# A change to a kernel

A Trainium2 kernel in raw Bass. Each change is traced through the code before it is run; then its result is given, and at the end why.

## The inputs

From the reference program:

~~~python
kernel_name = 'mk_conv_attn_hybrid_d4_conv_nhwc256_r4_d57b45'
~~~

The reference program's inputs, by name, type and shape:

~~~text
x: float32 [32, 16, 16, 64]
L0_conv_Wq: float32 [64, 64]
L0_conv_bq: float32 [64]
L0_conv_Wk: float32 [64, 64]
L0_conv_bk: float32 [64]
L0_conv_Wv: float32 [64, 64]
L0_conv_bv: float32 [64]
L0_conv_Wo: float32 [64, 64]
L0_conv_bo: float32 [64]
L0_conv_logit_scale: float32 [8, 1, 1]
L0_conv_cpb_w1: float32 [128, 2]
L0_conv_cpb_b1: float32 [128]
L0_conv_cpb_w2: float32 [8, 128]
L1_conv_Wr: float32 [64, 16]
L1_conv_br: float32 [16]
L1_conv_gamma: float32 [16]
L1_conv_beta: float32 [16]
L1_conv_mean: float32 [16]
L1_conv_var: float32 [16]
L1_conv_Ws: float32 [16, 144]
L1_conv_bs: float32 [144]
L1_conv_Wi: float32 [64, 64]
L1_conv_bi: float32 [64]
L2_attn_W_qkv: float32 [64, 192]
L2_attn_b_qkv: float32 [192]
L2_attn_W_out: float32 [64, 64]
L2_attn_b_out: float32 [64]
L2_ffn_Wr: float32 [64, 8]
L2_ffn_br: float32 [8]
L2_ffn_W1: float32 [8, 64, 128]
L2_ffn_b1: float32 [8, 128]
L2_ffn_W2: float32 [8, 128, 64]
L2_ffn_b2: float32 [8, 64]
L2_ffn_gamma: float32 [64]
L2_ffn_beta: float32 [64]
L3_attn_w_norm1: float32 [64]
L3_attn_w_qkv: float32 [64, 192]
L3_attn_w_out: float32 [64, 64]
L3_attn_b_out: float32 [64]
L3_attn_w_norm2: float32 [64]
L3_ffn_router_w: float32 [8, 64]
L3_ffn_w1: float32 [8, 682, 64]
L3_ffn_w2: float32 [8, 64, 682]
L3_ffn_w3: float32 [8, 682, 64]
~~~

## The kernel

This version passes the check below. Parts that the changes do not touch are left out, as marked.

~~~python
import concourse.bass as bass
from concourse import mybir
from contextlib import ExitStack
import numpy as np
F32, F16 = mybir.dt.float32, mybir.dt.float16
I32, U32 = mybir.dt.int32, mybir.dt.uint32
ALU = mybir.AluOpType
ACT = mybir.ActivationFunctionType
AX = mybir.AxisListType.X
B, HH, WW, C = 32, 16, 16, 64
HALF = B // 2
N = HH * WW
P = 2 * C
COLS = HALF * N
CHUNK = 512
NCH = COLS // CHUNK
WS, SS, HEADS, DH = 8, 4, 8, 8
WT = WS * WS
NWIN = N // WT
PAIRS = COLS // WT
HP = HEADS // 2
VW = 34
RR, KK, PH = 16, 9, HH + 2
E, FH = 8, 128
HB, NHB = 114, 6
TILES = COLS // 128
HID3 = HB * NHB
SLOTS = 512
SUB = SLOTS // 128
ROUND = 2
NT = (2 * COLS + E * (SLOTS - 1)) // SLOTS
MATS = ["ident", "mean", "centre", "pair", "head", "sum", "stack",
        "wq0", "wk0", "wv0", "wo0", "wi1", "wr1", "wq2t", "wk2t", "wv2", "wo2",
        "wq4", "wk4", "wv4", "wo4", "rt3", "rt5", "before", "iota", "half0", "half1"]
VECS = (["bq0", "bk0", "bv0", "bo0", "ls0", "bi1", "br1", "ga1", "be1", "mu1", "va1",
# ... lines 36 to 40 left out
M = {n: i for i, n in enumerate(MATS)}
V = {n: i for i, n in enumerate(VECS)}
STEPS = {
# ... lines 44 to 74 left out
PLACE = {}
# ... lines 76 to 80 left out
def network(nc, xw_d, xi_d, mats_d, vecs_d, feats_d, cw1_d, wmask_d, taps_d, wexp_d,
            w1l2_d, w2l2_d, w1l3_d, w3l3_d, w2l3_d, out_d, slots_d, results_d):
    with ExitStack() as ctx:
        def sb(name, shape):
            return ctx.enter_context(nc.sbuf_tensor(name, shape, F32))
        sems = {}
        def S(step):
            name = PLACE.get(step, (step, 0))[0]
            if name not in sems:
                sems[name] = nc.alloc_semaphore(name)
            return sems[name]
        def when(step, n):
            return S(step), PLACE.get(step, (step, 0))[1] + n
        X = sb("X", [P, COLS])
        A = sb("A", [P, COLS])
        T1 = sb("T1", [P, COLS])
        T2 = sb("T2", [P, COLS])
# ... lines 98 to 100 left out
        KVS = sb("KVS", [P, HALF, 128])
        KSS = sb("KSS", [P, HALF, 128])
# ... lines 103 to 105 left out
        expert2 = ctx.enter_context(nc.sbuf_tensor("expert2", [1, HALF], I32))
        index = ctx.enter_context(nc.sbuf_tensor("index", [P, 2, 2 * TILES], U32))
        ident16 = ctx.enter_context(nc.sbuf_tensor("ident16", [P, 128], F16))
        expert = ctx.enter_context(nc.sbuf_tensor("expert", [1, 2 * NT // ROUND], I32))
        rows = sb("rows", [P, 2, 128])
        mats = sb("mats", [P, len(MATS), 128])
        vecs = sb("vecs", [P, len(VECS)])
        small = sb("small", [P, 1024])
        bank = [ctx.enter_context(nc.psum_tensor(f"bank{i}", [P, CHUNK], F32)) for i in range(NCH)]
        def mat(name):
            return mats[:, M[name], :]
        def vec(name, n=1):
            return vecs[:, V[name]:V[name] + n]
        def ch(t, c, p0=0, p1=P):
            return t[p0:p1, c * CHUNK:(c + 1) * CHUNK]
        VX = big[:, 0:PAIRS * HP * VW].rearrange("p (n w) -> p n w", w=VW)
# ... lines 122 to 127 left out
        PAD = big[:, 0:HALF * PH * PH].rearrange("p (b r c) -> p b r c", b=HALF, r=PH)
# ... lines 129 to 143 left out
        QB = [stage[:, s * 128:(s + 1) * 128] for s in range(2)]
        OB = [stage[:, 256 + s * 128:256 + (s + 1) * 128] for s in range(2)]
        KX = [stage[:, 512 + s * 512:1024 + s * 512] for s in range(2)]
        SC = [stage[:, 1536 + s * 512:2048 + s * 512] for s in range(2)]
        PR = [stage[:, 2560 + s * 512:3072 + s * 512] for s in range(2)]
        PT = [stage[:, 3584 + s * 512:4096 + s * 512] for s in range(2)]
        PROD = [stage[:, s * 512:(s + 1) * 512] for s in range(4)]
        PROD_HI = [stage[:, 2048 + s * 256:2304 + s * 256].bitcast(F16) for s in range(4)]
        PROD_LO = [stage[:, 3072 + s * 256:3328 + s * 256].bitcast(F16) for s in range(4)]
# ... lines 153 to 185 left out
        def gn_vector(dve, t, src, src_sem, src_val):
# ... lines 187 to 202 left out
            dve.wait_ge(*when(t + "_grpc", 2))
            nc.vector.tensor_tensor(gvar, grp[:, 16:32], gsq, ALU.subtract).then_inc(S(t + "_var"), 1)
            dve.wait_ge(*when(t + "_rs", 1))
            for b in range(HALF):
                nc.vector.tensor_scalar(A3[:, b, :], src[:, b, :], grp[:, b:b + 1], grs[:, b:b + 1],
                                        ALU.subtract, ALU.mult).then_inc(S(t + "_norm"), 1)
        def gn_tensor(pe, t):
            pe.wait_ge(*when(t + "_gst", 2))
            nc.tensor.matmul(bank[0][:, 0:32], mat("pair"), gst, start=True, stop=True).then_inc(S(t + "_grp"), 1)
        def gn_scalar(act, t):
            act.wait_ge(*when(t + "_var", 1))
            nc.scalar.activation(gsd, gvar, ACT.Ln, bias=vec("eps5")).then_inc(S(t + "_sd"), 1)
            act.wait_ge(*when(t + "_sd", 1))
            nc.scalar.activation(grs, gsd, ACT.Exp, scale=-0.5).then_inc(S(t + "_rs"), 1)
        def ln_tensor(pe, t, src, ready, val, left=None, also=None):
            def var(c):
                pe.wait_ge(*when(t + "_sq", c + 1))
                if c >= 3:
                    pe.wait_ge(*when(t + "_ln", c - 2))
                else:
                    pe.wait_ge(*when(ready, left or val(4 + c)))
                nc.tensor.matmul(bank[4 + c % 3][:, :], mat("mean"), ch(T2, c), start=True, stop=True) \
                    .then_inc(S(t + "_var"), 1)
            for c in range(NCH):
                pe.wait_ge(*when(ready, val(c)))
                if c >= 4:
                    pe.wait_ge(*when(t, c - 3))
                nc.tensor.matmul(bank[c % 4][:, :], mat("centre"), ch(src, c), start=True, stop=True) \
                    .then_inc(S(t + "_cen"), 1)
                if c >= 1:
                    var(c - 1)
                if also and c >= 3:
                    also(c - 3)
            var(NCH - 1)
            if also:
                for c in range(NCH - 3, NCH):
                    also(c)
        def ln_scalar(act, t, eps):
            act.preload_act_table_set("natural_log_exp_and_others")
            def rstd(c):
                act.wait_ge(*when(t + "_var", c + 1))
                nc.scalar.activation(ch(T2, c), bank[4 + c % 3][:, :], ACT.Ln, bias=vec(eps)).then_inc(S(t + "_ln"), 1)
                act.wait_ge(*when(t + "_ln", c + 1))
                nc.scalar.activation(ch(T2, c), ch(T2, c), ACT.Exp, scale=-0.5).then_inc(S(t + "_rstd"), 1)
            for c in range(NCH):
                act.wait_ge(*when(t + "_cen", c + 1))
                nc.scalar.activation(ch(T2, c), bank[c % 4][:, :], ACT.Square).then_inc(S(t + "_sq"), 1)
                if c >= 1:
                    rstd(c - 1)
            rstd(NCH - 1)
        def ln_vector(dve, t, dst):
            for c in range(NCH):
                dve.wait_ge(*when(t + "_rstd", c + 1))
                nc.vector.tensor_tensor(ch(dst, c), bank[c % 4][:, :], ch(T2, c), ALU.mult).then_inc(S(t), 1)
        def rms_scalar(act, t, src, ready, eps):
            for c in range(NCH):
                act.wait_ge(*when(ready, c + 1))
                nc.scalar.activation(ch(T2, c), ch(src, c), ACT.Square).then_inc(S(t + "_sq"), 1)
            for c in range(NCH):
                act.wait_ge(*when(t + "_ms", c + 1))
                nc.scalar.activation(ch(T2, c), bank[c][:, :], ACT.Ln, bias=vec(eps)).then_inc(S(t + "_ln"), 1)
                act.wait_ge(*when(t + "_ln", c + 1))
                nc.scalar.activation(ch(T2, c), ch(T2, c), ACT.Exp, scale=-0.5).then_inc(S(t + "_rstd"), 1)
        def rms_tensor(pe, t):
            for c in range(NCH):
                pe.wait_ge(*when(t + "_sq", c + 1))
                nc.tensor.matmul(bank[c][:, :], mat("mean"), ch(T2, c), start=True, stop=True) \
                    .then_inc(S(t + "_ms"), 1)
        def steps(eng, f, last):
            for k in range(NWIN):
                f(k, k)
            with eng.Fori(1, HALF) as b:
                for w in range(NWIN):
                    f(b * NWIN + w, w)
            for k in range(PAIRS, PAIRS + last):
                f(k, k % NWIN)
        def at(k, lag):
            n = k - lag
            return n if not isinstance(k, int) or 0 <= n < PAIRS else None
        def reused(eng, name, n, per=1):
            if not isinstance(n, int) or n >= 2:
                eng.wait_ge(*when(name, (n - 1) * per))
        def steps2(eng, f, last):
            for k in range(2):
                f(k, k)
            with eng.Fori(1, HALF // 2) as b:
                for p in range(2):
                    f(b * 2 + p, p)
            for k in range(HALF, HALF + last):
                f(k, k % 2)
        def at2(k, lag):
            n = k - lag
            return n if not isinstance(k, int) or 0 <= n < HALF else None
        def steps3(eng, f):
            for r in range(ROUND):
                f(0, r)
            with eng.Fori(1, NT) as b:
                for r in range(ROUND):
                    f(b, r)
        def later(n, k):
            return not isinstance(n, int) or n >= k
        def low_parts(k):
            return ("tap_low_odd", k // KK * (KK // 2) + k % KK // 2 + 1) if k % KK % 2 else \
                ("tap_low_even", k // KK * (KK // 2 + 1) + k % KK // 2 + 1)
        route = sb("route", [HALF, 512])
        lg, lc, ld, wk, o1, o2 = (route[:, 16 * i:16 * i + 16] for i in range(6))
        lg3, wk3, o13, o23 = (v.rearrange("p (h e) -> p h e", e=E) for v in (lg, wk, o1, o2))
        s2a, s2b, s2f = route[:, 96:98], route[:, 98:100], route[:, 100:102]
        gdiag = route[:, 256:512]
        odiag = T3[0:HALF, 512:1024]
        kdiag = route[:, 160:224]
        hot2, hotx = T3[:, 1024:1536], T3[:, 1536:2048]
        XS2 = [T4[:, 2048 * h:2048 * h + 2048].bitcast(F16) for h in range(2)]
        lg5, wk5, o15, o25 = (ch(T1, i).rearrange("p (n e) -> p n e", e=E) for i in range(4))
        s5a, s5b, s5f = (T1[:, 2048 + 64 * i:2112 + 64 * i] for i in range(3))
        sel5, tot5, pre5a, pre5b, pos5, prod5 = (ch(T3, i) for i in range(6))
        nt5, end5, end5b, start5 = (T3[:, 3072 + 16 * i:3088 + 16 * i] for i in range(4))
        slot5 = T3[:, 3200:3328]
        cmp5 = T3[0:1, 3328:3328 + 2 * NT * E]
        exp5 = T3[0:1, 4000:4000 + 2 * NT]
        pack5 = cmp5[:, 0:2 * NT // ROUND]
        big16 = big[:, :].bitcast(F16)
        ups = big16[:, 0:E * 4 * HID3].rearrange("p (e v n) -> p e v n", e=E, v=4)
        downs = l2w[:, :].bitcast(F16)[0:HB, 0:E * NHB * 2 * C].rearrange("p (n) -> p n")
        w2v = downs.rearrange("p (e k v c) -> p e k v c", e=E, k=NHB, v=2)
        WS5 = [stage[:, HID3 * i:HID3 * i + HID3] for i in range(2)]
        zeros5 = stage[:, 2560:4608]
        rows5 = T2[:, :].bitcast(F16)
        rows5v = rows5.rearrange("p (j h v) -> p j h v", h=2, v=128)
        xtok = T4.rearrange("p (j h c) -> p j h c", h=2, c=C)
        G5 = [t.rearrange("p (j k c) -> p j k c", k=2, c=C) for t in (A[:, :], X[:, :])]
        s16 = stage[:, :].bitcast(F16)
        XS = [s16[:, SLOTS * i:SLOTS * i + SLOTS].rearrange("p (i v) -> p i v", v=128) for i in range(2)]
        XT = [s16[:, SLOTS * (2 + i):SLOTS * (3 + i)] for i in range(2)]
# ... lines 337 to 342 left out
        HID = [stage[:, 256 * i:256 * i + 256] for i in range(4)]
        HID_HI = [stage[:, 1024 + 128 * i:1152 + 128 * i].bitcast(F16) for i in range(4)]
        HID_LO = [stage[:, 1536 + 128 * i:1664 + 128 * i].bitcast(F16) for i in range(4)]
        MIX = [stage[:, 2048 + 256 * i:2304 + 256 * i] for i in range(2)]
        CAPACITY = float(-(-B * N * 5 // 4 // E))
        block = ctx.enter_context(nc.Block())
        @block.sync
        def _(sp):
            sp.dma_start(T2[0:2, :], feats_d).then_inc(S("loaded_feats"), 16)
            sp.dma_start(cw1, cw1_d).then_inc(S("loaded_feats"), 16)
            sp.dma_start(vecs[:, :], vecs_d).then_inc(S("loaded_vecs"), 16)
            sp.dma_start(T1[:, :], xw_d).then_inc(S("loaded_xw"), 16)
            sp.dma_start(mats[:, :, :], mats_d).then_inc(S("loaded_mats"), 16)
            sp.dma_start(wmask, wmask_d).then_inc(S("loaded_wmask"), 16)
            sp.wait_ge(*when("bm_low", NWIN))
# ... lines 358 to 367 left out
            for h in range(2):
                flat = slots_d[h].rearrange("(p a) v -> p (a v)", p=128)
                n = NT * SLOTS
                for i in range(4):
                    sp.dma_start(flat[:, i * n // 4:(i + 1) * n // 4],
                                 zeros5.bitcast(F16)[:, 0:n // 4]).then_inc(S("slots_zero"), 16)
            sp.wait_ge(*when("slots_zero", 128))
            for i in range(2 * E):
# ... lines 376 to 383 left out
            def load5(t, s, h):
                if later(t, 2):
                    sp.wait_ge(*when("turned5", t - 1))
                rows = slots_d[h][bass.ds((t - h * NT) * SLOTS, SLOTS), :]
                sp.dma_start(XS[s], rows.rearrange("(p i) v -> p i v", i=SUB)).then_inc(S(f"loaded_xs_{s}"), 16)
            def store5(t, s, h):
                sp.wait_ge(*when("y5", t + 1))
                rows = results_d[h][bass.ds((t - h * NT) * SLOTS, SLOTS), :]
                sp.dma_start(rows.rearrange("(p i) c -> p i c", i=SUB), Y5[s]).then_inc(S(f"stored_y_{s}"), 16)
# ... lines 393 to 419 left out
            sp.wait_ge(*when("stored", 16 * 2 * NCH))
        @block.gpsimd
        def _(pool):
            nc.gpsimd.memset(big[:, 0:PAIRS * HP * VW], 0.0).then_inc(S("vx_zero"), 1)
            pool.wait_ge(*when("loaded_mats", 16))
            nc.gpsimd.tensor_copy(wv16[:, 0, :], mat("wv0")).then_inc(S("wv_high"), 1)
            pool.wait_ge(*when("wv_high", 1))
            nc.gpsimd.tensor_tensor(wv16[:, 1, :], mat("wv0"), wv16[:, 0, :], ALU.subtract).then_inc(S("wv_low"), 1)
            for c in range(NCH):
                pool.wait_ge(*when("g0_norm", 2 * (c + 1)))
                nc.gpsimd.tensor_copy(ch(A16[0], c), ch(A, c)).then_inc(S("a16_high"), 1)
                pool.wait_ge(*when("a16_high", c + 1))
                nc.gpsimd.tensor_tensor(ch(A16[1], c), ch(A, c), ch(A16[0], c), ALU.subtract) \
                    .then_inc(S("a16_low"), 1)
            def stage_keys(k, w):
                n, s = at(k, 0), w % 2
                if n is None:
                    return
                pool.wait_ge(*when("q_norm", (NCH if not isinstance(n, int) else n // NWIN // 2 + 1)))
                pool.wait_ge(*when("k_norm", (NCH if not isinstance(n, int) else n // NWIN // 2 + 1)))
                reused(pool, "l0_scores", n)
                nc.gpsimd.tensor_tensor(QB[s].rearrange("p (h q) -> p h q", h=2),
                                        T1[:, bass.ds(n * WT, WT)].unsqueeze(1).broadcast_to([P, 2, WT]),
                                        vec("half0", 2).unsqueeze(2).broadcast_to([P, 2, WT]),
                                        ALU.mult).then_inc(S("l0_staged"), 1)
                nc.gpsimd.tensor_tensor(KX[s].rearrange("p (h k) -> p h k", h=HEADS),
                                        T2[:, bass.ds(n * WT, WT)].unsqueeze(1).broadcast_to([P, HEADS, WT]),
                                        hmask.unsqueeze(2).broadcast_to([P, HEADS, WT]),
                                        ALU.mult).then_inc(S("l0_staged"), 1)
            pool.wait_ge(*when("hmask", 1))
            steps(pool, stage_keys, 0)
            pool.wait_ge(*when("l0_pv", PAIRS))
            nc.gpsimd.memset(big[:, 0:HALF * PH * PH], 0.0).then_inc(S("pad_zero"), 1)
            pool.wait_ge(*when("loaded_taps", 32))
            nc.gpsimd.tensor_copy(wexp16[:, :, 0, :], wexp).then_inc(S("taps16"), 1)
            nc.gpsimd.tensor_copy(taps16, taps).then_inc(S("taps16"), 1)
            pool.wait_ge(*when("taps16", 2))
            nc.gpsimd.tensor_tensor(wexp16[:, :, 1, :], wexp, wexp16[:, :, 0, :], ALU.subtract).then_inc(S("taps16"), 1)
            for k in range(NCH * KK):
                if k % KK % 2 == 1:
                    pool.wait_ge(*when("tap_high", k + 1))
                    nc.gpsimd.tensor_tensor(PROD_LO[k % 4], PROD[k % 4], PROD_HI[k % 4], ALU.subtract) \
                        .then_inc(S("tap_low_odd"), 1)
            pool.wait_ge(*when("loaded_l2", 32))
            nc.gpsimd.memset(down2, 0.0).then_inc(S("w2_zero"), 1)
            w1v = w1l2.rearrange("p (e n) -> p e n", e=E)
            w2v2 = w2l2.rearrange("p (e c) -> p e c", e=E)
            d2v = down2.rearrange("p (e v z) -> p e v z", e=E, v=2)
            nc.gpsimd.tensor_copy(up2[:, :, 0, :], w1v).then_inc(S("l2_split"), 1)
            pool.wait_ge(*when("w2_zero", 1))
            nc.gpsimd.tensor_copy(d2v[:, :, 0, C:2 * C], w2v2).then_inc(S("l2_split"), 1)
            pool.wait_ge(*when("l2_split", 2))
            nc.gpsimd.tensor_tensor(up2[:, :, 1, :], w1v, up2[:, :, 0, :], ALU.subtract).then_inc(S("l2_split"), 1)
            nc.gpsimd.tensor_tensor(d2v[:, :, 1, C:2 * C], w2v2, d2v[:, :, 0, C:2 * C], ALU.subtract) \
                .then_inc(S("l2_split"), 1)
            pool.wait_ge(*when("y3_kept", HALF))
            nc.gpsimd.memset(zeros5, 0.0).then_inc(S("zeros5"), 1)
            for i in range(3 * E):
                pool.wait_ge(*when(f"loaded_l3_{i % 2}", 16 * (i // 2 + 1)))
                if i < 2 * E:
                    src, hi, lo = WS5[i % 2], ups[:, i // 2, 2 * (i % 2), :], ups[:, i // 2, 2 * (i % 2) + 1, :]
                else:
                    src = WS5[i % 2][0:HB, 0:NHB * C].rearrange("p (k c) -> p k c", c=C)
                    hi, lo = w2v[:, i - 2 * E, :, 0, :], w2v[:, i - 2 * E, :, 1, :]
                nc.gpsimd.tensor_copy(hi, src).then_inc(S("ups_split"), 1)
                pool.wait_ge(*when("ups_split", 2 * i + 1))
                nc.gpsimd.tensor_tensor(lo, src, hi, ALU.subtract).then_inc(S("ups_split"), 1)
            pool.wait_ge(*when("index5", 2))
            pool.wait_ge(*when("rows5_low", NCH))
            pool.wait_ge(*when("slots_zero", 128))
            for h in range(2):
                for j in range(TILES):
                    for k in range(2):
                        n = 2 * j + h
                        pool.indirect_dma_start(
                            slots_d[h], bass.IndirectOffsetOnAxis(ap=index[:, k, n:n + 1], axis=0),
                            rows5[:, n * 128:(n + 1) * 128], None).then_inc(S(f"scattered_{h}"), 16)
            for h in range(2):
                for s in range(2):
                    pool.wait_ge(*when(f"stored_y_{s}", 16 * ((NT + 1 - s) // 2 if h == 0 else NT)))
                for j in range(TILES):
                    for k in range(2):
                        n = 2 * j + h
                        pool.indirect_dma_start(
                            G5[h][:, j, k, :], None, results_d[h],
                            bass.IndirectOffsetOnAxis(ap=index[:, k, n:n + 1], axis=0)).then_inc(S(f"gathered_{h}_{j // 4}"), 16)
        @block.vector
        def _(dve):
            dve.wait_ge(*when("loaded_mats", 16))
            dve.wait_ge(*when("loaded_vecs", 16))
            nc.vector.tensor_tensor(hmask, mats[:, M["head"], 0:64:8], mats[:, M["head"], 64:128:8],
                                    ALU.add).then_inc(S("hmask"), 1)
            nc.vector.tensor_copy(ident16[:, :], mat("ident")).then_inc(S("ident16"), 1)
# ... lines 513 to 518 left out
            gn_vector(dve, "g0", xw3, "loaded_xw", lambda c: 16)
            for t, T in (("q", T1), ("k", T2)):
                for c in range(NCH):
                    dve.wait_ge(*when(t + "_proj", c + 1))
# ... lines 523 to 553 left out
            for w in range(NWIN):
                dve.wait_ge(*when("bm_high", w + 1))
                nc.vector.tensor_tensor(BM16[:, w, 1, :], ch(X, w), BM16[:, w, 0, :], ALU.subtract) \
                    .then_inc(S("bm_low"), 1)
            dve.wait_ge(*when("vx_zero", 1))
# ... lines 559 to 566 left out
            def softmax_and_out(k, w):
                n, s = at(k, 0), w % 2
                if n is not None:
# ... lines 570 to 575 left out
                    nc.vector.tensor_tensor(sc, biased, rowmax[s].unsqueeze(2).broadcast_to([P, HEADS, WT]),
                                            ALU.subtract).then_inc(S("l0_shifted"), 1)
                n = at(k, 2)
                if n is not None:
# ... lines 580 to 585 left out
                    for h in range(2):
                        nc.vector.tensor_scalar(rmask[s].rearrange("p (g h x) -> p g h x", h=2, x=2)[:, :, h, :],
                                                rd, vec(f"half{h}"), None, ALU.mult).then_inc(S("l0_rmask"), 1)
                    dve.wait_ge(*when("l0_rmask", (n + 1) * 2))
                    reused(dve, "l0_ot", n)
# ... lines 591 to 612 left out
            dve.wait_ge(*when("bn_rs", 1))
            nc.vector.tensor_tensor(bnv[:, 4:5], vec("br1"), vec("mu1"), ALU.subtract).then_inc(S("bn_v"), 1)
            dve.wait_ge(*when("bn_v", 1))
            nc.vector.tensor_tensor(sc_, bnv[:, 2:3], vec("ga1"), ALU.mult).then_inc(S("bn_v"), 1)
# ... lines 617 to 622 left out
            for c in range(NCH):
                dve.wait_ge(*when("r_high", c + 1))
                low = ch(R16, c, C, P)
                nc.vector.tensor_tensor(low, ch(T1, c, C, P), low, ALU.subtract).then_inc(S("r_low"), 1)
            def tap_low(k):
                if k % KK % 2 == 0:
                    dve.wait_ge(*when("tap_high", k + 1))
                    nc.vector.tensor_tensor(PROD_LO[k % 4], PROD[k % 4], PROD_HI[k % 4], ALU.subtract) \
                        .then_inc(S("tap_low_even"), 1)
# ... lines 632 to 691 left out
            for b in range(HALF):
                dve.wait_ge(*when("kv2", 4 * (b // 4 + 1)))
                nc.vector.scalar_tensor_tensor(KVS[:, b, :], bank[b // 4][:, (b % 4) * 128:(b % 4 + 1) * 128],
                                               krs[:, b:b + 1], mat("sum"), ALU.mult, ALU.mult) \
                    .then_inc(S("kv2_kept"), 1)
            for c in range(NCH):
                dve.wait_ge(*when("q2_guard", c + 1))
                dve.wait_ge(*when("q2_s2", c + 1))
                nc.vector.scalar_tensor_tensor(ch(T1, c), bank[4 + c % 4][:, :], 2.0 ** 40, ch(T1, c),
                                               ALU.mult, ALU.max).then_inc(S("q2_clip"), 1)
                if c >= 2:
                    dve.wait_ge(*when("q2_rs", c - 1))
                    nc.vector.tensor_tensor(ch(T2, c - 2), ch(T2, c - 2), ch(T1, c - 2), ALU.mult) \
                        .then_inc(S("q2_ready"), 1)
            for c in range(NCH - 2, NCH):
                dve.wait_ge(*when("q2_rs", c + 1))
                nc.vector.tensor_tensor(ch(T2, c), ch(T2, c), ch(T1, c), ALU.mult).then_inc(S("q2_ready"), 1)
            for c in range(NCH):
                dve.wait_ge(*when("o2_proj", c + 1))
                nc.vector.scalar_tensor_tensor(ch(X, c), bank[c][:, :], vec("bo2"), ch(X, c), ALU.add, ALU.add) \
                    .then_inc(S("x3_ready"), 1)
            ln_vector(dve, "a3", A)
            for c in range(NCH):
                dve.wait_ge(*when("a3", c + 1))
                nc.vector.tensor_reduce(xmean[:, 2 * c:2 * c + 2], ch(A, c).rearrange("p (b n) -> p b n", n=N),
                                        AX, ALU.add).then_inc(S("r3_mean"), 1)
            for n in range(2 * NCH):
                dve.wait_ge(*when("xs2_high", n + 1))
                low = ch(XS2[n % 2], n // 2, C, P)
                nc.vector.tensor_tensor(low, bank[4 + n % 4][C:P, :], low, ALU.subtract).then_inc(S("xs2_low"), 1)
            links = [0]
            def link(instruction):
                links[0] += 1
                instruction.then_inc(S("link"), 1)
                dve.wait_ge(*when("link", links[0]))
            def top2(p, n, probs, work, one1, one2, max1, max2, first):
                def spread(v):
                    return v.unsqueeze(2).broadcast_to([p, n, E])
                rank = vec("rank0", E)[0:p, :].unsqueeze(1).broadcast_to([p, n, E])
                for one, best, src in ((one1, max1, probs), (one2, max2, work)):
                    link(nc.vector.tensor_reduce(best, src, AX, ALU.max))
                    link(nc.vector.tensor_tensor(one, src, spread(best), ALU.is_ge))
                    link(nc.vector.tensor_tensor(one, one, rank, ALU.mult))
                    link(nc.vector.tensor_reduce(first, one, AX, ALU.max))
                    link(nc.vector.tensor_tensor(one, rank, spread(first), ALU.is_equal))
                    if one is one1:
                        link(nc.vector.scalar_tensor_tensor(work, one, -4.0, probs, ALU.mult, ALU.add))
            def softmax_vector(p, n, z, m, t):
                link(nc.vector.tensor_reduce(m, z, AX, ALU.max))
                nc.vector.tensor_tensor(z, z, m.unsqueeze(2).broadcast_to([p, n, E]), ALU.subtract) \
                    .then_inc(S(t + "_in"), 1)
                dve.wait_ge(*when(t + "_exp", 1))
                link(nc.vector.tensor_reduce(m, z, AX, ALU.add))
                link(nc.vector.reciprocal(m, m))
                link(nc.vector.tensor_tensor(z, z, m.unsqueeze(2).broadcast_to([p, n, E]), ALU.mult))
# ... lines 747 to 758 left out
            top2(HALF, 2, lg3, wk3, o13, o23, s2a, s2b, s2f)
            nc.vector.tensor_tensor(s2b, s2b, s2a, ALU.subtract).then_inc(S("sm3_in"), 1)
            dve.wait_ge(*when("sm3_exp", 1))
            link(nc.vector.tensor_scalar(s2a, s2b, 1.0, None, ALU.add))
            link(nc.vector.reciprocal(s2a, s2a))
            link(nc.vector.tensor_tensor(s2b, s2a, s2b, ALU.mult))
            eye = mats[0:HALF, M["ident"], 0:HALF]
            for k, (one, g) in enumerate(((o13, s2a), (o23, s2b))):
                for h in range(2):
# ... lines 768 to 778 left out
            nc.vector.tensor_tensor(gdiag.rearrange("p (b g) -> p b g", g=16),
                                    mats[0:HALF, M["ident"], 0:HALF].unsqueeze(2).broadcast_to([HALF, HALF, 16]),
                                    o1.unsqueeze(1).broadcast_to([HALF, HALF, 16]), ALU.mult) \
                .then_inc(S("r3_diag"), 1)
# ... lines 783 to 815 left out
            def mix3(b, p):
                dve.wait_ge(*when("down3", 4 * (b + 1)))
                at_ = bass.ds(b * N, N)
                for i in range(2):
                    nc.vector.scalar_tensor_tensor(MIX[p], bank[4 + p][:, i * N:(i + 1) * N],
                                                   gate2[:, bass.ds(b * 2 + i, 1)], MIX[p] if i else A[:, at_],
                                                   ALU.mult, ALU.add).then_inc(S("mix3"), 1)
                    dve.wait_ge(*when("mix3", 2 * b + i + 1))
                nc.vector.tensor_scalar(T1[:, at_], MIX[p], y2b[:, bass.ds(b, 1)], None, ALU.add) \
                    .then_inc(S("y3_kept"), 1)
            def image_vector(k, p):
                b = at2(k, 0)
                if b is not None:
                    for u in range(4):
                        n = 4 * b + u
                        dve.wait_ge(*when("high3", n + 1))
                        if later(n, 4):
                            dve.wait_ge(*when("down3", n - 3))
                        nc.vector.tensor_tensor(HID_LO[u], HID[u], HID_HI[u], ALU.subtract).then_inc(S("low3"), 1)
                b = at2(k, 1)
                if b is not None:
                    mix3(b, (p + 1) % 2)
# ... lines 838 to 942 left out
            for c in range(NCH):
                dve.wait_ge(*when("rows5_high", c + 1))
                r = rows5v[:, 4 * c:4 * c + 4]
                nc.vector.tensor_tensor(r[:, :, :, C:], bank[3 + c % 4][:, :].rearrange("p (j h c) -> p j h c", h=2, c=C),
                                        r[:, :, :, 0:C], ALU.subtract).then_inc(S("rows5_low"), 1)
            c5 = cmp5.rearrange("p (h t e) -> p h t e", h=2, e=E)
            for h in range(2):
# ... lines 950 to 961 left out
            def tile_vector(b, s):
                t = 2 * b + s
                for k in range(NHB):
                    n, q = t * NHB + k, k % 3
                    dve.wait_ge(*when("silu5", n + 1))
                    if later(n, 3):
                        dve.wait_ge(*when("low5", n - 2))
                    nc.vector.tensor_tensor(H5[q], bank[3 + q][0:HB, :], S5[q], ALU.mult).then_inc(S("hid5"), 1)
                    if later(n, 1):
                        low5(n - 1, (k - 1) % 3)
                    if k == 2 and later(t, 1):
                        sum5(t - 1, (s - 1) % 2)
            def low5(n, q):
                dve.wait_ge(*when("high5", n + 1))
                if later(n, 3):
                    dve.wait_ge(*when("down5", n - 2))
                nc.vector.tensor_tensor(LO5[q], H5[q], HI5[q], ALU.subtract).then_inc(S("low5"), 1)
            def sum5(t, s):
                dve.wait_ge(*when("y5_high", t + 1))
                y = bank[6 + s][:, :].rearrange("p (i v c) -> p i v c", v=2, c=C)
                nc.vector.tensor_tensor(Y5[s], Y5[s], y[:, :, 1, :], ALU.add).then_inc(S("y5"), 1)
# ... lines 983 to 1002 left out
        def _(act):
# ... lines 1004 to 1024 left out
            def exp_and_copies(k, w):
# ... lines 1026 to 1031 left out
                if n is not None:
                    act.wait_ge(*when("l0_turned", n + 1))
                    reused(act, "l0_pv", n)
                    nc.scalar.activation(PT[s], bank[2 + s][:, :], ACT.Copy).then_inc(S("l0_pt"), 1)
                n = at(k, 3)
                if n is not None:
# ... lines 1038 to 1059 left out
            for k in range(NCH * KK):
                act.wait_ge(*when("tap_prod", k + 1))
                if k >= 4:
                    act.wait_ge(*when("tap_summed", k - 3))
                nc.scalar.activation(PROD_HI[k % 4], PROD[k % 4], ACT.Copy).then_inc(S("tap_high"), 1)
            ln_scalar(act, "a2", "eps5")
            for c in range(NCH):
                act.wait_ge(*when("k2_biased", c + 1))
                nc.scalar.activation(ch(T1, c), ch(T1, c), ACT.Square).then_inc(S("k2_sq"), 1)
            for c in range(NCH):
                act.wait_ge(*when("k2_ready", c + 1))
                nc.scalar.activation(ch(T2, c), ch(T1, c), ACT.Square).then_inc(S("k2_fourth"), 1)
            act.wait_ge(*when("k2_clip", 1))
            nc.scalar.activation(kln, knorm, ACT.Ln).then_inc(S("k2_ln"), 1)
# ... lines 1074 to 1078 left out
            def q_rs(c):
                act.wait_ge(*when("q2_clip", c + 1))
                nc.scalar.activation(ch(T1, c), ch(T1, c), ACT.Ln, bias=vec("tiny")).then_inc(S("q2_ln"), 1)
                act.wait_ge(*when("q2_ln", c + 1))
                nc.scalar.activation(ch(T1, c), ch(T1, c), ACT.Exp, scale=-0.5, bias=vec("ln20")) \
                    .then_inc(S("q2_rs"), 1)
            for c in range(NCH):
                act.wait_ge(*when("q2_proj", c + 1))
                nc.scalar.activation(ch(T2, c), bank[c % 4][:, :], ACT.Square, bias=bqc).then_inc(S("q2_sq"), 1)
                act.wait_ge(*when("q2_sq", c + 1))
                nc.scalar.activation(ch(T4, c), ch(T2, c), ACT.Square).then_inc(S("q2_fourth"), 1)
                act.wait_ge(*when("q2_s1", c + 1))
                nc.scalar.activation(ch(T1, c), bank[c % 4][:, :], ACT.Square, scale=1e-12 * 2.0 ** 20,
                                     bias=vec("guard")).then_inc(S("q2_guard"), 1)
                if c >= 1:
                    q_rs(c - 1)
            q_rs(NCH - 1)
            for c in range(NCH):
                act.wait_ge(*when("t2", c + 1))
                nc.scalar.activation(ch(T1, c), bank[c][:, :], ACT.Identity, bias=vec("bv2")) \
                    .then_inc(S("t2_kept"), 1)
            ln_scalar(act, "a3", "eps5")
            for n in range(2 * NCH):
                act.wait_ge(*when("xs2_sel", n + 1))
                nc.scalar.activation(ch(XS2[n % 2], n // 2), bank[4 + n % 4][:, :], ACT.Copy).then_inc(S("xs2_high"), 1)
            for t in ("sm1", "sm2"):
                act.wait_ge(*when(t + "_in", 1))
                nc.scalar.activation(lg, lg, ACT.Exp).then_inc(S(t + "_exp"), 1)
            act.wait_ge(*when("sm3_in", 1))
            nc.scalar.activation(s2b, s2b, ACT.Exp).then_inc(S("sm3_exp"), 1)
            act.preload_act_table(ACT.Gelu)
            def high3(n, u):
                act.wait_ge(*when("gelu3", n + 1))
                if later(n, 4):
                    act.wait_ge(*when("down3", n - 3))
                nc.scalar.activation(HID_HI[u], HID[u], ACT.Copy).then_inc(S("high3"), 1)
            def image_scalar(k, p):
                b = at2(k, 0)
                for u in range(4):
                    if b is not None:
                        n = 4 * b + u
                        act.wait_ge(*when("up3", n + 1))
                        if later(n, 4):
                            act.wait_ge(*when("low3", n - 3))
                        nc.scalar.activation(HID[u], bank[u][:, 0:N], ACT.Gelu, bias=b1sel[:, bass.ds(n, 1)]) \
                            .then_inc(S("gelu3"), 1)
                        if later(n, 1):
                            high3(n - 1, (u - 1) % 4)
                    elif u == 0:
                        high3(4 * HALF - 1, 3)
            act.wait_ge(*when("expert2", 1))
            steps2(act, image_scalar, 1)
            ln_scalar(act, "l3", "eps5")
            ln_scalar(act, "a4", "eps5")
            rms_scalar(act, "n4", A, "a4", "eps6")
            for t, T in (("k", T3), ("q", T2)):
                for c in range(NCH):
                    act.wait_ge(*when(t + "4_neg", c + 1))
# ... lines 1137 to 1146 left out
            for c in range(NCH):
                act.wait_ge(*when("x_turned", c + 1))
                nc.scalar.activation(ch(T4, c), bank[3 + c % 4][:, :], ACT.Copy).then_inc(S("xtok"), 1)
            for c in range(NCH):
                act.wait_ge(*when("a_turned", c + 1))
                nc.scalar.activation(rows5v[:, 4 * c:4 * c + 4, :, 0:C],
                                     bank[3 + c % 4][:, :].rearrange("p (j h c) -> p j h c", h=2, c=C), ACT.Copy) \
                    .then_inc(S("rows5_high"), 1)
            def turned_x(t, s):
                act.wait_ge(*when("turned5", t + 1))
                nc.scalar.activation(XT[s], bank[6 + s][:, :], ACT.Copy).then_inc(S("xt5"), 1)
            def high5(n, q):
                act.wait_ge(*when("hid5", n + 1))
                if later(n, 3):
                    act.wait_ge(*when("down5", n - 2))
                nc.scalar.activation(HI5[q], H5[q], ACT.Copy).then_inc(S("high5"), 1)
            def result5(t, s, b):
                act.wait_ge(*when("down5", NHB * t + NHB))
                if later(t, 2):
                    act.wait_ge(*when(f"stored_y_{s}", 16 * b))
                y = bank[6 + s][:, :].rearrange("p (i v c) -> p i v c", v=2, c=C)
                nc.scalar.activation(Y5[s], y[:, :, 0, :], ACT.Copy).then_inc(S("y5_high"), 1)
            def tile_scalar(b, s, final=False):
                t = 2 * b + s
# ... lines 1171 to 1193 left out
        def _(pe):
# ... lines 1195 to 1295 left out
            def tap_sum(k):
                c, t = k // KK, k % KK
                pe.wait_ge(*when(*low_parts(k)))
                if t == 0 and c >= 2:
                    pe.wait_ge(*when("x2_ready", c - 1))
                nc.tensor.matmul(bank[4 + c % 2][:, :], taps16[:, t, :], PROD_HI[k % 4], start=(t == 0), stop=False)
                nc.tensor.matmul(bank[4 + c % 2][:, :], taps16[:, t, :], PROD_LO[k % 4], start=False,
                                 stop=(t == KK - 1)).then_inc(S("tap_summed"), 1)
# ... lines 1304 to 1337 left out
            for b in range(HALF):
                pe.wait_ge(*when("k2_fourth", b // 2 + 1))
                for j in range(2):
                    mm = nc.tensor.matmul(bank[4][:, b:b + 1], T2[:, (2 * b + j) * 128:(2 * b + j + 1) * 128],
                                          vec("one"), start=(j == 0), stop=(j == 1))
            mm.then_inc(S("k2_norm"), 1)
# ... lines 1344 to 1350 left out
            def q_sums(c):
                pe.wait_ge(*when("q2_sq", c + 1))
                nc.tensor.matmul(bank[c % 4][:, :], mat("sum"), ch(T2, c), start=True, stop=True) \
                    .then_inc(S("q2_s1"), 1)
                pe.wait_ge(*when("q2_fourth", c + 1))
                if c >= 4:
                    pe.wait_ge(*when("q2_clip", c - 3))
                nc.tensor.matmul(bank[4 + c % 4][:, :], mat("sum"), ch(T4, c), start=True, stop=True) \
                    .then_inc(S("q2_s2"), 1)
# ... lines 1360 to 1364 left out
                nc.tensor.matmul(bank[c % 4][:, :], mat("wq2t"), ch(A, c), start=True, stop=True) \
                    .then_inc(S("q2_proj"), 1)
                if c >= 1:
                    q_sums(c - 1)
            q_sums(NCH - 1)
            pe.wait_ge(*when("q2_clip", NCH))
            for c in range(NCH):
                pe.wait_ge(*when("q2_ready", c + 1))
                for i in range(2):
                    b = 2 * c + i
                    nc.tensor.matmul(bank[c][:, i * N:(i + 1) * N], mat("wv2"), A[:, b * N:(b + 1) * N],
                                     start=True, stop=False)
                    mm = nc.tensor.matmul(bank[c][:, i * N:(i + 1) * N], KVS[:, b, :], T2[:, b * N:(b + 1) * N],
                                          start=False, stop=True)
                mm.then_inc(S("t2"), 1)
            for c in range(NCH):
                pe.wait_ge(*when("t2_kept", c + 1))
                nc.tensor.matmul(bank[c][:, :], mat("wo2"), ch(T1, c), start=True, stop=True) \
                    .then_inc(S("o2_proj"), 1)
            ln_tensor(pe, "a3", X, "x3_ready", lambda c: c + 1)
            pe.wait_ge(*when("a3", NCH))
            for n in range(2 * NCH):
                if n >= 4:
                    pe.wait_ge(*when("xs2_low", n - 3))
                nc.tensor.matmul(bank[4 + n % 4][:, :], mat(f"half{n % 2}"), ch(A, n // 2), start=True, stop=True) \
                    .then_inc(S("xs2_sel"), 1)
            pe.wait_ge(*when("r3_mean", NCH))
            nc.tensor.matmul(bank[0][0:HALF, 0:16], xmean, mat("rt3")[:, 0:16], start=True, stop=True) \
                .then_inc(S("r3_logits"), 1)
            pe.wait_ge(*when("r3_rw", 1))
            nc.tensor.matmul(bank[1][0:HALF, 0:16], vec("one")[0:HALF, :].broadcast_to([HALF, HALF]), lc,
                             start=True, stop=True).then_inc(S("r3_load"), 1)
            pe.wait_ge(*when("r3_hot", 6))
            ones = vec("one")[0:HALF, :].broadcast_to([HALF, 128])
            nc.tensor.matmul(bank[3][:, :], ones, odiag, start=True, stop=True).then_inc(S("r3_chosen"), 1)
            nc.tensor.matmul(bank[2][:, 256:320], ones, kdiag, start=True, stop=True).then_inc(S("r3_chosen"), 1)
            pe.wait_ge(*when("r3_diag", 1))
            nc.tensor.matmul(bank[6][:, 0:256], vec("one")[0:HALF, :].broadcast_to([HALF, 128]), gdiag,
                             start=True, stop=True).then_inc(S("r3_gates"), 1)
            pe.wait_ge(*when("expert2", 1))
            pe.wait_ge(*when("l2_split", 4))
            pe.wait_ge(*when("xs2_low", 2 * NCH))
            def down3(n, i, p, e):
                h, k = i // 2, i % 2
                pe.wait_ge(*when("low3", n + 1))
                for v, H in ((0, HID_HI[i]), (1, HID_HI[i]), (0, HID_LO[i])):
                    mm = nc.tensor.matmul(bank[4 + p][:, k * N:(k + 1) * N],
                                          down2[:, bass.ds(e * (6 * C) + (v * 3 * C + (1 - h) * C), 2 * C)], H,
                                          start=(i == 0 and v == 0 and H is HID_HI[i]),
                                          stop=(i == 3 and H is HID_LO[i]), skip_group_check=True)
                mm.then_inc(S("down3"), 1)
            def image_tensor(k, p):
                b = at2(k, 0)
                v = pe.value_load(expert2[0:1, bass.ds(HALF - 1 if b is None else b, 1)], min_val=0, max_val=E ** 7 - 1)
                e = [pe.snap((v >> (3 * i)) & (E - 1), min_val=0, max_val=E - 1) for i in range(7)]
                if b is None:
                    for i in range(1, 4):
                        down3(4 * HALF - 4 + i, i, (p + 1) % 2, e[3 + i])
                    return
                for u in range(4):
                    n = 4 * b + u
                    if later(n, 4):
                        pe.wait_ge(*when("gelu3", n - 3))
                    for v in range(2):
                        mm = nc.tensor.matmul(bank[u][:, 0:N],
                                              l2w[:, 0:E * FH].bitcast(F16)[:, bass.ds(e[3 + u] * (2 * FH) + v * FH, FH)],
                                              XS2[u // 2][:, bass.ds(b * N, N)], start=(v == 0), stop=(v == 1))
                    mm.then_inc(S("up3"), 1)
                    if u == 3:
# ... lines 1434 to 1476 left out
            for c in range(NCH):
                if c >= 4:
                    pe.wait_ge(*when("z4", c - 3))
                    pe.wait_ge(*when("o4", c - 3))
                for t, W, k in (("den4", KSS, 0), ("num4", KVS, 4)):
                    for i in range(2):
                        b = 2 * c + i
                        mm = nc.tensor.matmul(bank[k + c % 4][:, i * N:(i + 1) * N], W[:, b, :],
                                              T2[:, b * N:(b + 1) * N], start=True, stop=True)
                    mm.then_inc(S(t), 1)
            pe.wait_ge(*when("o4", NCH))
# ... lines 1488 to 1491 left out
            def logits5(c):
                pe.wait_ge(*when("x5_ready", NCH))
                pe.wait_ge(*when("a5", c + 1))
                for j in range(4 * c, 4 * c + 4):
                    mm = nc.tensor.matmul(bank[7][:, 16 * j:16 * j + 16], A[:, j * 128:(j + 1) * 128],
                                          mat("rt5")[:, 0:16], start=True, stop=True)
                mm.then_inc(S("r5_logits"), 1)
# ... lines 1499 to 1518 left out
            def turn5(b, s):
                t = 2 * b + s
                pe.wait_ge(*when(f"loaded_xs_{s}", 16 * (b + 1)))
                if later(t, 2):
                    pe.wait_ge(*when("y5", t - 1))
                for i in range(SUB):
                    mm = nc.tensor.matmul(bank[6 + s][:, i * 128:(i + 1) * 128], XS[s][:, i, :], ident16[:, :],
                                          start=True, stop=True)
                mm.then_inc(S("turned5"), 1)
            def down5(n, t, k, s, e):
                pe.wait_ge(*when("low5", n + 1))
                q = k % 3
                w = e * (NHB * 2 * C) + k * 2 * C
                for v, H in enumerate((LO5[q], HI5[q])):
                    for i in range(SUB):
                        mm = nc.tensor.matmul(bank[6 + s][:, i * 128:(i + 1) * 128], H[:, i * 128:(i + 1) * 128],
                                              downs[:, bass.ds(w, 2 * C)], start=(k == 0 and v == 0 and i == 0),
                                              stop=(k == NHB - 1 and v == 1 and i == SUB - 1), skip_group_check=True)
                mm.then_inc(S("down5"), 1)
            def experts_of(b):
                v = pe.value_load(expert[0:1, bass.ds(b, 1)], min_val=0, max_val=E ** (ROUND + 1) - 1)
                return [pe.snap((v >> (3 * i)) & (E - 1), min_val=0, max_val=E - 1) for i in range(ROUND + 1)]
# ... lines 1541 to 1558 left out
            def tiles_of(b, first=False, final=False):
                e = experts_of(b)
                for r in range(ROUND):
                    tile_tensor(b, r, e[r + 1], final and r == ROUND - 1,
                                None if first and r == 0 else e[r])
                return e[ROUND]
# ... lines 1565 to 1571 left out
def blocks(w):
    a, b = w.shape
    m = np.zeros((128, 128), np.float32)
    m[:a, :b] = w
    m[64:64 + a, b:2 * b] = w
    return m
def constants():
# ... lines 1579 to 1587 left out
    mats = {"ident": eye, "mean": same / 64, "centre": eye - same / 64, "pair": pair, "head": head,
# ... lines 1589 to 1591 left out
            "iota": np.tile(np.arange(128, dtype=np.float32), (128, 1))}
# ... lines 1593 to 1617 left out
def halves(x):
    return np.ascontiguousarray(x.reshape(2, HALF, N, C).transpose(0, 3, 1, 2).reshape(P, COLS))
_INS = ["xw", "xi", "mats", "vecs", "feats", "cw1", "wmask", "taps", "wexp", "w1l2", "w2l2", "w1l3", "w3l3", "w2l3"]
OUTPUT_NAMES = [("out_0", (P, COLS))]
def kernel(x, **w):
# ... lines 1623 to 1626 left out
    mats, feats, wmask, taps, widx = constants()
# ... lines 1628 to 1639 left out
    def twice(v):
        m = blocks(v)
        m[:, 64:96] = m[:, 0:32]
        return m
# ... lines 1644 to 1686 left out
    arr["w1l2"] = np.ascontiguousarray(np.tile(w["L2_ffn_W1"].transpose(1, 0, 2).reshape(C, E * FH), (2, 1)))
# ... lines 1688 to 1699 left out
    for name in _INS:
        a = arr[name]
        arrays[f"in_{name}"] = a
        args.append(nc.dram_tensor(f"in_{name}", a.shape, F32, kind="ExternalInput").ap())
    args.append(nc.dram_tensor("out_0", (P, COLS), F32, kind="ExternalOutput").ap())
    n = NT * SLOTS
    args.append([nc.dram_tensor(f"slots{h}", (n, 2 * C), F16, kind="Internal").ap() for h in range(2)])
    args.append([nc.dram_tensor(f"results{h}", (n, C), F32, kind="Internal").ap() for h in range(2)])
# ... lines 1708 to 1712 left out
~~~

## The check

Each version is built for the chip and then run in the instruction-level simulator with its race detector on. The run must end, and the outputs must be finite and agree with the reference within bounds. A version can fail by a data race, a semaphore race, a deadlock, NaN or inf, wrong values, a read of memory that it has not written, or a refusal by the build. The simulator fills memory that was never written with NaN and refuses most reads of bytes that still belong to an earlier tile. The race detector takes semaphore waits and drains, with what follows from them, as order. Queue order serves between TensorE's matmuls and transposes, except in the row-tile case below; on another engine it does not order a compute instruction's write after an earlier compute instruction's read, whatever the distance. It also counts as data races, when nothing orders them, two engines on one PSUM bank and 32-partition quadrant, reads included; two matmuls from different row tiles of one tiling mode into one bank and quadrant; and two Pool instructions in which different Q7 cores both read or both write the same 16 partitions, the cores being counted from each operand's start partition. A wait on an engine's compute instruction covers its earlier compute instructions. Most reads of SBUF or PSUM bytes last written under another tensor's name are refused, padding included.

## Change 1, to the kernel above

~~~diff
--- before.py
+++ after.py
@@ -312,6 +312,8 @@
         odiag = T3[0:HALF, 512:1024]
         kdiag = route[:, 160:224]
         hot2, hotx = T3[:, 1024:1536], T3[:, 1536:2048]
+        half16 = KSS[:, 0, :].bitcast(F16).rearrange("p (h n) -> p h n", h=2)
+        X16 = [T2[:, 2048 * v:2048 * v + 2048].bitcast(F16) for v in range(2)]
         XS2 = [T4[:, 2048 * h:2048 * h + 2048].bitcast(F16) for h in range(2)]
         lg5, wk5, o15, o25 = (ch(T1, i).rearrange("p (n e) -> p n e", e=E) for i in range(4))
         s5a, s5b, s5f = (T1[:, 2048 + 64 * i:2112 + 64 * i] for i in range(3))
@@ -472,6 +474,10 @@
             nc.gpsimd.tensor_tensor(up2[:, :, 1, :], w1v, up2[:, :, 0, :], ALU.subtract).then_inc(S("l2_split"), 1)
             nc.gpsimd.tensor_tensor(d2v[:, :, 1, C:2 * C], w2v2, d2v[:, :, 0, C:2 * C], ALU.subtract) \
                 .then_inc(S("l2_split"), 1)
+            for c in range(NCH):
+                pool.wait_ge(*when("x16_high", c + 1))
+                nc.gpsimd.tensor_tensor(ch(X16[1], c), ch(A, c), ch(X16[0], c), ALU.subtract) \
+                    .then_inc(S("x16_low"), 1)
             pool.wait_ge(*when("y3_kept", HALF))
             nc.gpsimd.memset(zeros5, 0.0).then_inc(S("zeros5"), 1)
             for i in range(3 * E):
@@ -710,15 +716,12 @@
                 dve.wait_ge(*when("o2_proj", c + 1))
                 nc.vector.scalar_tensor_tensor(ch(X, c), bank[c][:, :], vec("bo2"), ch(X, c), ALU.add, ALU.add) \
                     .then_inc(S("x3_ready"), 1)
+            nc.vector.tensor_copy(half16, mats[:, M["half0"]:M["half0"] + 2, :]).then_inc(S("half16"), 1)
             ln_vector(dve, "a3", A)
             for c in range(NCH):
                 dve.wait_ge(*when("a3", c + 1))
                 nc.vector.tensor_reduce(xmean[:, 2 * c:2 * c + 2], ch(A, c).rearrange("p (b n) -> p b n", n=N),
                                         AX, ALU.add).then_inc(S("r3_mean"), 1)
-            for n in range(2 * NCH):
-                dve.wait_ge(*when("xs2_high", n + 1))
-                low = ch(XS2[n % 2], n // 2, C, P)
-                nc.vector.tensor_tensor(low, bank[4 + n % 4][C:P, :], low, ALU.subtract).then_inc(S("xs2_low"), 1)
             links = [0]
             def link(instruction):
                 links[0] += 1
@@ -1098,14 +1101,21 @@
                 nc.scalar.activation(ch(T1, c), bank[c][:, :], ACT.Identity, bias=vec("bv2")) \
                     .then_inc(S("t2_kept"), 1)
             ln_scalar(act, "a3", "eps5")
-            for n in range(2 * NCH):
+            act.wait_ge(*when("a3", NCH))
+            for c in range(NCH):
+                nc.scalar.activation(ch(X16[0], c), ch(A, c), ACT.Copy).then_inc(S("x16_high"), 1)
+            def half_inputs(n):
                 act.wait_ge(*when("xs2_sel", n + 1))
-                nc.scalar.activation(ch(XS2[n % 2], n // 2), bank[4 + n % 4][:, :], ACT.Copy).then_inc(S("xs2_high"), 1)
+                nc.scalar.activation(ch(XS2[n % 2], n // 2), bank[4 + n % 4][:, :], ACT.Copy).then_inc(S("xs2"), 1)
             for t in ("sm1", "sm2"):
                 act.wait_ge(*when(t + "_in", 1))
                 nc.scalar.activation(lg, lg, ACT.Exp).then_inc(S(t + "_exp"), 1)
+            for n in range(NCH):
+                half_inputs(n)
             act.wait_ge(*when("sm3_in", 1))
             nc.scalar.activation(s2b, s2b, ACT.Exp).then_inc(S("sm3_exp"), 1)
+            for n in range(NCH, 2 * NCH):
+                half_inputs(n)
             act.preload_act_table(ACT.Gelu)
             def high3(n, u):
                 act.wait_ge(*when("gelu3", n + 1))
@@ -1383,17 +1393,21 @@
                     .then_inc(S("o2_proj"), 1)
             ln_tensor(pe, "a3", X, "x3_ready", lambda c: c + 1)
             pe.wait_ge(*when("a3", NCH))
-            for n in range(2 * NCH):
-                if n >= 4:
-                    pe.wait_ge(*when("xs2_low", n - 3))
-                nc.tensor.matmul(bank[4 + n % 4][:, :], mat(f"half{n % 2}"), ch(A, n // 2), start=True, stop=True) \
-                    .then_inc(S("xs2_sel"), 1)
             pe.wait_ge(*when("r3_mean", NCH))
             nc.tensor.matmul(bank[0][0:HALF, 0:16], xmean, mat("rt3")[:, 0:16], start=True, stop=True) \
                 .then_inc(S("r3_logits"), 1)
             pe.wait_ge(*when("r3_rw", 1))
             nc.tensor.matmul(bank[1][0:HALF, 0:16], vec("one")[0:HALF, :].broadcast_to([HALF, HALF]), lc,
                              start=True, stop=True).then_inc(S("r3_load"), 1)
+            pe.wait_ge(*when("half16", 1))
+            for n in range(2 * NCH):
+                pe.wait_ge(*when("x16_low", n // 2 + 1))
+                if n >= 4:
+                    pe.wait_ge(*when("xs2", n - 3))
+                for v in range(2):
+                    mm = nc.tensor.matmul(bank[4 + n % 4][64 * v:64 * v + 64, :], half16[:, n % 2, 64 * v:64 * v + 64],
+                                          ch(X16[v], n // 2), start=True, stop=True)
+                mm.then_inc(S("xs2_sel"), 1)
             pe.wait_ge(*when("r3_hot", 6))
             ones = vec("one")[0:HALF, :].broadcast_to([HALF, 128])
             nc.tensor.matmul(bank[3][:, :], ones, odiag, start=True, stop=True).then_inc(S("r3_chosen"), 1)
@@ -1403,7 +1417,7 @@
                              start=True, stop=True).then_inc(S("r3_gates"), 1)
             pe.wait_ge(*when("expert2", 1))
             pe.wait_ge(*when("l2_split", 4))
-            pe.wait_ge(*when("xs2_low", 2 * NCH))
+            pe.wait_ge(*when("xs2", 2 * NCH))
             def down3(n, i, p, e):
                 h, k = i // 2, i % 2
                 pe.wait_ge(*when("low3", n + 1))
~~~

### Trace

1. The diff, in order.
 - Views: `half16` is fp16 [128,2,128] over `KSS[:, 0, :]`. `X16[0]` and `X16[1]` are fp16 [128,4096] over T2 fp32 columns 0:2048 and 2048:4096.
 - Pool: eight subtractions write `X16[1]` from A and `X16[0]`, waiting `x16_high`, raising `x16_low`.
 - DVE: a `tensor_copy` writes `half16` and raises `half16`. The sixteen `xs2_low` subtractions, which read banks 4..7, are removed.
 - ACT: waits `a3` NCH, then makes eight copies into `X16[0]`. The sixteen XS2 copies become `half_inputs`, raising `xs2`, eight before `sm3_exp` and eight after it.
 - PE: the selection loop moves behind `r3_load` and becomes two 64-column fp16 matmuls per n into banks 4..7.
 - PE: the last wait becomes `xs2` 16.

2. Shapes. COLS = 16*256 = 4096 and NCH = 8. A slice of 2048 fp32 is 4096 fp16, so `ch(X16[v], 7)` is fp16 3584:4096, in range. `KSS[:, 0, :]` is 128 fp32, or 256 fp16 = 2*128. `half0` and `half1` are adjacent in MATS, so the slice has two matrices. No space is added.

3. Is T2 free when ACT writes `X16[0]`? The last users are the a3 norm: mean matmuls, Ln/Exp and `ln_vector`. ACT waits `a3` 8, and DVE's eighth product follows every `a3_rstd` and each read of T2. That closes it. Pool writes `X16[1]` for c=0 after `x16_high` 1, which follows the same wait. For c=7 it waits 8. Each low part has its high part first.

4. When is T2 written again? The next printed writer is `ln_scalar(act, "l3", ...)`, on ACT after `half_inputs(15)`. That waited `xs2_sel` 16, so the PE reads are complete, and PE had waited `x16_low` 8, so Pool's reads are too. Closed.

5. `half16`. DVE writes it before PE waits `half16` 1. KSS is next read in `den4` of layer 4, with its writer in left-out lines. The full aliases of KSS are not printed; nothing shown reads it here. Zeros and ones are exact in fp16.

6. Values. Previously rows 0:64 of XS2 held fp16(half h of A) and rows 64:128 held the remainder in fp16. Now v=0 selects the high part into partitions 0:64 and v=1 the low part into 64:128. Each output is a single fp16 value in fp32, so the ACT copy to fp16 is exact. The meaning agrees, provided `half` repeats its selection over both column halves, as the old subtraction at `[C:P]` required.

7. The matmul operands. lhsT is [128,64] and rhs [128,512], both fp16 in SBUF; the output is 64 partitions at start 0 or 64, one 2 KiB bank. Both use all rows, hence one row tile and two column tiles. The Trainium skill's PSUM page says `first_mm` clears only the written quadrants, so v=1 leaves v=0 alone. Only the second matmul increments; the tensor-engine page states that matmuls complete in program order, so the count covers both.

8. Does the moved order deadlock? PE: `r3_logits`, `r3_load` after `r3_rw`, then the loop. Trips n=0..3 need only `half16` and `x16_low` 1 or 2. n=4 waits `xs2` 1. ACT reaches `half_inputs(0)` after `sm2_in`; DVE work up to there needs at most `r3_logits` and `r3_load` on the printed PE queue, both already issued. n=12 waits `xs2` 9, given after `sm3_in`, which DVE raises from `top2` without new PE work. Pool reaches its new loop after `l2_split` 4 and before `y3_kept`. No cycle appears.

9. Bank reuse inside the loop. n=4 writes bank 4 after `xs2` 1, the copy of n=0. n=10 writes bank 6 after `xs2` 7, the copy of n=6. n=14 writes bank 6 after `xs2` 11, the copy of n=10. n=15 writes bank 7 after `xs2` 12. At exit PE knows only of copies 0..11. Entry is safe: the `a3` wait covers the a3 reads of banks 4..6, and `x3_ready` 8 covers bank 7.

10. Who touches banks 4..7 next? PE issues `r3_chosen` on banks 3 and 2, then waits `r3_diag` 1 and writes `bank[6][:, 0:256]` for `r3_gates`. ACT's `half_inputs(14)` reads all of bank 4 + 14 % 4 = 6 and raises `xs2` to 15. Is that read ordered before the gates matmul?
 - PE's own waits on `xs2` stop at 12. The `xs2` 16 wait stands after `r3_gates`.
 - The waits in between are `r3_hot` 6 and `r3_diag` 1, both raised by DVE. DVE waits `sm3_exp` 1, and ACT raises that before `half_inputs(8)`. So this chain covers copies 0..7 only.
 - In the old code DVE itself ran all sixteen `xs2_low` subtractions before the router, so `r3_diag` implied that bank 6 had been read by ACT and DVE alike. That removed block carried the order.

11. Could a left-out DVE line near `r3_hot` supply it? `xs2` is a new name, and no DVE line in the diff waits on it. ACT's printed queue raises nothing else between `sm3_exp` and the Gelu preload. The other path, `xs2_sel` 16, shows PE's writes done, not ACT's reads. So the read of n=14 and the gates write lack an order in every quadrant of bank 6. The PSUM page counts a PE write beside a ScalarE read in one bank and quadrant as a collision.

12. Remaining place: the image loop. `up3` in banks 0..3 and `down3` in banks 4 and 5 start after the `xs2` 16 wait, so copies of n=12 and 13 are complete. XS2 is complete there too. Nothing further is found.

13. Weighing. Shapes, values, T2 reuse and progress close. The one fault is bank 6: the ACT copy for n=14, now placed after `sm3_exp`, against the `r3_gates` matmul, whose waits reach only copies 0..11. No semaphore chain joins them, so the forecast is that the race detector reports a PSUM data race there.

Verdict before the run: it fails with a data race (chance of passing: 5 in 100).

### Result

The version failed with a data race.

~~~text
PsumBankConflict: PSUM bank conflict (core 0): PE WRITE(bank6) and the earlier Activation READ(bank6) both use PSUM bank 6, partitions 0-31, and nothing orders them: the earlier instruction is Activation instruction #492 and engine PE is only synchronized with Activation instructions through #489.
Prior Instruction I-4278 : ACT Activation wait:S[xs2_sel]>=15 out=[dt.float16@T34_set+11776:[[16384, 128], [1, 512]]] in=[dt.float32@bank6_set:[[512, 128], [1, 512]], 0, 1, 0] func=ActivationFunctionType.Copy  update:S[xs2]++1
Current Instruction I-6922 :  PE Matmult wait:S[l2_vector]>=101 out=[dt.float32@bank6_set:[[512, 128], [1, 256]]] in=[dt.float32@route_set+256:[[512, 16], [1, 256]], dt.float32@vecs_set+29:[[82, 16], [0, 128]]] start_tensor_calc=True stop_tensor_calc=True tile_size=(32, 128) tile_position=(0, 0)  update:S[pe_summed]++1
~~~

## Trying a fix

Step 10 found it. Activation #492, waiting `xs2_sel` 15, is the n=14 copy from bank 6; #489, three earlier, is n=11, the last that PE's `xs2` 12 covers. Matmult I-6922 is `r3_gates`. The `xs2` 16 wait must precede it.

~~~diff
--- before.py
+++ after.py
@@ -1413,4 +1413,5 @@
             nc.tensor.matmul(bank[3][:, :], ones, odiag, start=True, stop=True).then_inc(S("r3_chosen"), 1)
             nc.tensor.matmul(bank[2][:, 256:320], ones, kdiag, start=True, stop=True).then_inc(S("r3_chosen"), 1)
+            pe.wait_ge(*when("xs2", 2 * NCH))
             pe.wait_ge(*when("r3_diag", 1))
             nc.tensor.matmul(bank[6][:, 0:256], vec("one")[0:HALF, :].broadcast_to([HALF, 128]), gdiag,
@@ -1418,5 +1419,4 @@
             pe.wait_ge(*when("expert2", 1))
             pe.wait_ge(*when("l2_split", 4))
-            pe.wait_ge(*when("xs2", 2 * NCH))
             def down3(n, i, p, e):
                 h, k = i // 2, i % 2
~~~

All sixteen copies now precede `r3_gates`, and the image loop stays behind the same wait. Copies 8 to 15 need only `sm3_in`, `xs2_sel` and ACT's own order; PE has already issued every selection by then, so no cycle arises. No count or space changes. The remaining risk is a left-out user of T2 or KSS that the first fault hid, which seems less likely than a pass. Chance of passing: 85 in 100.

The patched version passed the check.

The pass confirms that the new order closes the conflict without a deadlock in the simulator; the patched version was not run on a chip. It cures the fault. "The `xs2` 16 wait must precede it" overstates: 15 covers n = 14. The wait of 16 also holds `r3_gates` behind the n = 15 copy from bank 7, which this conflict does not need. No other printed place needs mending.

## Why change 1 failed

The deciding rule comes from the stated check: two engines on one PSUM bank and quadrant, reads included, need an order. In the passing kernel DVE waited for `xs2_high` and ran all sixteen `xs2_low` before the router, so `r3_diag` implied that bank 6 had been read. A chip can be harmed: the Trainium skill's PSUM page measured a TensorE write against a ScalarE read as `PSUM_COLLISION`, mostly with wrong read data.

The trace in hindsight. The forecast before the run was right. Steps 9 and 10 decided it and hold: the message's count agrees with theirs. Step 8's claim on DVE's needs for PE, step 4's next T2 writer, step 5's later use of KSS and step 11's search near `r3_hot` rested partly on left-out lines. The message settles step 11: no hidden DVE line supplied the order. The patched version's pass settles, for the simulator, the doubts on progress, values, T2 and `half16`.

To carry over. When a change removes or moves an engine's reads of PSUM banks, list every later access by another engine to those banks and quadrants, and count how far the order before it reaches among the remaining or new reads. A reuse wait for a count of n-3, as here, does not by itself cover the last four reads at loop exit; another wait must order those that a later access meets.
